# A change to a kernel

A Trainium2 kernel in raw Bass. Each change is traced through the code before it is run; then its result is given, and at the end why.

## The inputs

From the reference program:

~~~python
kernel_name = 'mk_gnn_resnorm_d4_gnn_r8_49c298'
~~~

The reference program's inputs, by name, type and shape:

~~~text
x: float32 [12500, 32]
src: int32 [412500]
dst: int32 [412500]
edge_attr_32: float32 [412500, 32]
edge_weight: float32 [412500]
L1_gnn_eps: float32 [5]
L1_gnn_W1: float32 [5, 32, 32]
L1_gnn_b1: float32 [5, 32]
L1_gnn_W2: float32 [5, 32, 32]
L1_gnn_b2: float32 [5, 32]
L2_gnn_weight: float32 [32, 32]
L3_gnn_w_src: float32 [32]
L3_gnn_w_tgt: float32 [32]
L3_gnn_gate_bias: float32 [1]
~~~

## The kernel

This version passes the check below. Parts that the changes do not touch are left out, as marked.

~~~python
from contextlib import ExitStack
import concourse.bass as bass
from concourse import mybir
F32 = mybir.dt.float32
BF16 = mybir.dt.bfloat16
I32 = mybir.dt.int32
ALU = mybir.AluOpType
ACT = mybir.ActivationFunctionType
X = mybir.AxisListType.X
P = 128
D = 32
G = 62
EC = P * G
HB = 98
NP = HB * P
BG = 14
BPC = HB // BG
SBG = 10
SBPC = -(-HB // SBG)
ROWS = P * HB
REC = D + 1
WIN = 256
YA = D + 1
BANK = 512
EPS = 1e-5
TILE = 125
# ... lines 27 to 32 stand in the diff
    def __init__(self, turn, slot):
        self.turn, self.slot = turn, slot
        self.number = 2 * turn + slot
class Block:
    layout = (BPC, BG)
    def __init__(self, turn, place):
        self.turn, self.place = turn, place
        self.per_chunk, self.n = self.layout
        self.per_turn = 2 * self.per_chunk
        self.number = self.per_turn * turn + place
        self.chunk = 2 * turn + place // self.per_chunk
        self.par = place // self.per_chunk
        self.b = place % self.per_chunk
        self.slot = place % 2
        self.h0 = self.n * self.b
        self.n = min(self.n, HB - self.h0)
        self.hs = slice(self.h0, self.h0 + self.n)
        self.across = slice(self.h0 * P, (self.h0 + self.n) * P)
    def ahead(self, k):
        past, place = divmod(self.place + k, self.per_turn)
        return type(self)(self.turn + past, place)
class SourceBlock(Block):
    layout = (SBPC, SBG)
def build_program(nc, x, src, dst, edge_attr, edge_weight, eps, w1, b1, w2, b2, w_lin, w_src, w_tgt,
                  gate_bias, out):
    N = x.shape[0]
    E = src.shape[0]
    L = eps.shape[0]
    NCH = -(-E // EC)
    TURNS = NCH // 2
    BLOCKS = NCH * BPC
    SBLOCKS = NCH * SBPC
    FULL = (NCH - 1) * EC
    LAST_P = (E - FULL) // G
    LAST_G = (E - FULL) % G
    NT = NP + 2 * P
    QUADS = E // (QUAD * TILE)
    TILES = QUAD * QUADS
    REST = N - (P - 1) * HB
    assert NCH % 2 == 0 and x.shape[1] == D and 0 < REST <= HB
    assert 96 <= LAST_P < P - 1 and LAST_G > 0 and E % (QUAD * TILE) == 0
    slot_dram = [nc.dram_tensor(f"slot_table{c}", (ROWS + EC, REC), F32, kind="Internal").ap() for c in range(NCH)]
    row_dram = nc.dram_tensor("row_table", (NCH, 2, HB, P), BF16, kind="Internal").ap()
    w_dram = nc.dram_tensor("slot_weight", (NCH, P, HB), F32, kind="Internal").ap()
    x2p_dram = nc.dram_tensor("x2_parts", (NT, 3 * D), BF16, kind="Internal").ap()
    bp_dram = nc.dram_tensor("target_parts", (NT, 4), BF16, kind="Internal").ap()
    t_dram = nc.dram_tensor("node_table", (NT, D), F32, kind="Internal").ap()
    y_dram = nc.dram_tensor("gated_table", (NT, D + 2), F32, kind="Internal").ap()
    z_dram = nc.dram_tensor("sum_table", (NT, REC), F32, kind="Internal").ap()
    with ExitStack() as ctx:
        def sb(name, shape, dt=F32, scope=ctx):
            return scope.enter_context(nc.sbuf_tensor(name, shape, dt))
        def sem(name):
            return ctx.enter_context(nc.semaphore(name))
# ... lines 87 to 104 left out
        recs = sb("recs", [P, 2, G, REC], F32, early)
# ... lines 106 to 137 left out
        before = sb("before", [P, 2, 31, HB, 2], BF16, sort)
# ... lines 139 to 180 left out
                words = small[:, :, :, :, :].rearrange("p r a n t -> p (r a n t)").bitcast(F32)
                self.w1_row = words[:, 0:P]
                self.w2_row = words[:, P:2 * P]
                self.wt = words[:, 2 * P:4 * P].rearrange("p (a g) -> p a g", a=2)
                self.inner = words[:, 4 * P:6 * P].rearrange("p (a g) -> p a g", a=2)
                self.inner2 = words[:, 6 * P:8 * P].rearrange("p (a g) -> p a g", a=2)
                self.b2_all = words[:, 8 * P:8 * P + D]
                self.vec_src = words[:, 8 * P + D:8 * P + 2 * D]
                self.vec_tgt = words[:, 8 * P + 2 * D:8 * P + 3 * D]
                self.b1_col = words[:, 9 * P:9 * P + 1]
                self.scale = words[:, 9 * P + 1:9 * P + 2]
                self.bias = words[:, 9 * P + 2:9 * P + 3]
                self.a = words[:, 10 * P:10 * P + HB]
                self.b = words[:, 11 * P:11 * P + HB]
                self.b_left = words[:, 12 * P:12 * P + HB]
                self.b_parts = words[:, 13 * P:13 * P + 2 * HB].bitcast(BF16).rearrange("p (b q) -> p b q", q=4)
        class GeneralRoom:
            def __init__(self, words):
                at = [0]
                def take(n, dt=F32):
                    at[0] += n
                    piece = words[0:TILE, at[0] - n:at[0]]
                    return piece if dt is F32 else piece.bitcast(dt)
                self.ends = take(2 * QUAD, I32).rearrange("p (a j) -> p a j", a=2)
                self.attr = take(QUAD * D).rearrange("p (j f) -> p j f", f=D)
                self.weight = take(QUAD)
                self.got, self.got2 = take(D + 2), take(D + 2)
                self.key, self.dump, self.count, self.logit, self.moved = (take(1), take(1), take(1), take(1),
                                                                           take(1))
                self.target = take(1, I32)
                self.wide, self.same, self.lower = take(TILE), take(TILE), take(TILE)
                self.msg, self.totals = take(REC), take(REC)
        gen = GeneralRoom(agg)
        room01 = NodeRoom(lo_bc, hot_d)
        room23 = NodeRoom(dl_bc, hot_d3)
        rooms = (room01, room01, room23, room23)
        grid = banks[:, :, :].rearrange("p c n -> p (c n)")[:, 0:HB * D].rearrange("p (b f) -> p b f", f=D)
        def far(bank, first, n):
            return banks[:, bank, first:first + n].bitcast(BF16).rearrange("p (h t) -> p h t", t=2)
        words_of = lambda tile: tile[:, :, :].rearrange("p h t -> p (h t)").bitcast(F32)
        far_h, far_r, far_lo, far_dl, far_d = (far(7, P, HB), far(7, 2 * P, P), far(7, 3 * P, G // 2),
                                               far(7, 3 * P + G // 2, G // 2), far(5, 0, WIN))
        groups = [range(h, min(h + 4, HB)) for h in range(0, HB, 4)]
        made, numbered, edges_in, x_in, cleared = (sem("made"), sem("numbered"), sem("edges_in"),
                                                   sem("x_in"), sem("cleared"))
        lows_made, lows_turned, base_made, base_spread, digits_made = (
            sem("lows_made"), sem("lows_turned"), sem("base_made"), sem("base_spread"), sem("digits_made"))
        hot_h_made, grouped, group_copied, prefixed, prefix_copied = (
            sem("hot_h_made"), sem("grouped"), sem("group_copied"), sem("prefixed"), sem("prefix_copied"))
        ranked, moved_made, moved_done, lodl_made, rows_turned, rows_copied = (
            sem("ranked"), sem("moved_made"), sem("moved_done"), sem("lodl_made"), sem("rows_turned"),
            sem("rows_copied"))
# ... lines 233 to 239 stand in the diff
        hot_d_made = [sem(f"hot_d_made{q}") for q in range(4)]
        gathered = [sem(f"gathered{q}") for q in range(4)]
        taken = [sem(f"taken{q}") for q in range(4)]
        first_made = {q: sem(f"first_made{q}") for q in (1, 2, 3)}
        rest_made = {q: sem(f"rest_made{q}") for q in (1, 2, 3)}
        second_made = {q: sem(f"second_made{q}") for q in (1, 2, 3)}
        msg_made = {q: sem(f"msg_made{q}") for q in (1, 2, 3)}
        summed = [sem(f"summed{q}") for q in range(4)]
        added = {q: sem(f"added{q}") for q in (0, 1, 3)}
        lo_in = [sem(f"lo_in{r}") for r in range(SBPC)]
        rec_back = [sem(f"rec_back{r}") for r in range(BPC)]
        dl_in = [sem(f"dl_in{r}") for r in range(BPC)]
        w_copied, w_out = sem("w_copied"), [sem(f"w_out{s}") for s in (0, 1)]
        chunk_in = [[sem(f"chunk_in{q}_{s}") for s in (0, 1)] for q in range(2)]
        logits_made, gated = sem("logits_made"), sem("gated")
        nodes_zeroed = sem("nodes_zeroed")
        turned = {q: sem(f"turned{q}") for q in (0, 1, 3)}
        params_cleared = {q: sem(f"params_cleared{q}") for q in (1, 2)}
        params_in = {q: sem(f"params_in{q}") for q in (1, 2)}
        tabled = sem("tabled")
        inner_made = {q: sem(f"inner_made{q}") for q in (1, 2)}
        inner_turned = {q: sem(f"inner_turned{q}") for q in (1, 2)}
        inner_copied = {q: sem(f"inner_copied{q}") for q in (1, 2)}
        hidden, rectified = sem("hidden"), sem("rectified")
        projected = {q: sem(f"projected{q}") for q in (1, 2)}
        evacuated = {q: sem(f"evacuated{q}") for q in (1, 2)}
        centred = [sem(f"centred{q}") for q in range(4)]
        rooted = [sem(f"rooted{q}") for q in range(4)]
        ready = [sem(f"ready{q}") for q in range(4)]
        stored = [sem(f"stored{q}") for q in range(4)]
        deg_made, deg_rooted = sem("deg_made"), sem("deg_rooted")
        ends_in, extra_in = lo_in[0:4], lo_in[4]
        rows_got = [[hot_t_made[j] for j in range(QUAD)], [hot_d_made[j] for j in range(QUAD)]]
        ends_got = rec_back[0:QUAD]
        tile_out = [dl_in[0:QUAD], [taken[j] for j in range(QUAD)]]
        keys_made, keys_turned = lo_in[5:7]
        same_made, tile_sum, totals_made = rec_back[4:7]
        tiles_done, z_zeroed, z_back = dl_in[4:7]
        gate_in, gate_out = chunk_in[0]
        quads_done = chunk_in[1][0]
        gen_ready = w_copied
# ... lines 281 to 286 stand in the diff
        def chunks(eng, first=0):
            with eng.Fori(first, TURNS - 1) as i:
                for slot in (0, 1):
                    yield Chunk(i, slot), False
            for slot in (0, 1):
                yield Chunk(TURNS - 1, slot), slot == 1
        def sweep(eng):
            with eng.Fori(0, TURNS - 1) as i:
                for place in range(14):
                    yield Block(i, place), 14
            for place in range(14):
                yield Block(TURNS - 1, place), 13 - place
        def source_sweep(eng):
            with eng.Fori(0, TURNS - 1) as i:
                for place in range(2 * SBPC):
                    yield SourceBlock(i, place), 2 * SBPC
            for place in range(2 * SBPC):
                yield SourceBlock(TURNS - 1, place), 2 * SBPC - 1 - place
        def straight():
            for n in range(BLOCKS):
                yield Block(n // 14, n % 14), BLOCKS - 1 - n
        def window_base(eng, entry):
            reg = eng.alloc_register(nc.get_next_instruction_name() + "_base")
            eng.load([reg], windows[0:1, bass.ds(entry, 1)])
            return eng.snap(reg, donate=True, min_val=0, max_val=NP)
        def fast_or_general(eng, fast, general):
            eng.wait_ge(flagged, 1)
            irregular = eng.value_load(flag[0:1, 0:1], min_val=0, max_val=1)
            with eng.If(irregular < 1):
                fast()
            with eng.Else():
                general()
        def node_view(table, cols):
            return table[0:NP, cols].rearrange("(l h) f -> l h f", h=HB)
        row = lambda v: v.rearrange("(a n) -> a n", a=1)
        last_layer = L - 1
        general_tables = (x, t_dram[0:N, :], t_dram[0:N, :], y_dram[0:N, :])
        block = ctx.enter_context(nc.Block())
        @block.sync
        def _(sp):
            sp.wait_ge(cleared, 2)
            for values, tile in ((src, src_n), (dst, dst_n)):
                sp.dma_start(tile[:, 0:NCH - 1, :], values[0:FULL].rearrange("(c p g) -> p c g", p=P, g=G)
                             ).then_inc(edges_in, 16)
                sp.dma_start(tile[0:LAST_P, NCH - 1, :],
                             values[FULL:FULL + LAST_P * G].rearrange("(p g) -> p g", g=G)).then_inc(edges_in, 16)
                sp.dma_start(tile[LAST_P:LAST_P + 1, NCH - 1, 0:LAST_G], row(values[E - LAST_G:E])
                             ).then_inc(edges_in, 16)
            sp.dma_start(dst_n[LAST_P:LAST_P + 1, NCH - 1, LAST_G:G], row(dst[E - (G - LAST_G):E])
                         ).then_inc(edges_in, 16)
            for p in range(LAST_P + 1, P):
                sp.dma_start(dst_n[p:p + 1, NCH - 1, :], row(dst[E - G:E])).then_inc(edges_in, 16)
            def zero_slots(number, zeroed):
                sp.dma_start(slot_dram[number][0:ROWS, :].rearrange(
                    "(p r) q -> p (r q)", p=P).rearrange("p (a w) -> p a w", a=BG),
                    zeros[:, :].unsqueeze(1).to_broadcast([P, BG, BG * REC // 2])
                ).then_inc(zeroed, 16)
            def zero_batch(j):
                sp.wait_ge(slots_zeroed[0], tables_zeroed(j - 1))
                for number in range(2 + BATCH * j, min(2 + BATCH * (j + 1), NCH)):
                    zero_slots(number, slots_zeroed[0])
            def load_recs(c):
                for k, (first, end) in enumerate(SPANS):
# ... lines 350 to 356 stand in the diff
                sp.dma_start(w_now[:, c.slot, :],
                             edge_weight[bass.ds(c.number * EC, EC)].rearrange("(p g) -> p g", g=G)
                             ).then_inc(recs_in[c.slot], 16)
            def load_last_recs(c):
                mid_row = FULL + LAST_P * G
                sp.dma_start(recs[0:LAST_P, c.slot, :, 0:D],
                             edge_attr[FULL:mid_row, :].rearrange("(p g) f -> p g f", g=G)
                             ).then_inc(recs_in[c.slot], 16)
                sp.dma_start(recs[LAST_P:LAST_P + 1, c.slot, 0:LAST_G, 0:D],
                             edge_attr[mid_row:E, :].rearrange("(p g) f -> p g f", p=1)
                             ).then_inc(recs_in[c.slot], 16)
                sp.dma_start(w_now[0:LAST_P, c.slot, :],
                             edge_weight[FULL:mid_row].rearrange("(p g) -> p g", g=G)
                             ).then_inc(recs_in[c.slot], 16)
                sp.dma_start(w_now[LAST_P:LAST_P + 1, c.slot, 0:LAST_G], row(edge_weight[mid_row:E])
                             ).then_inc(recs_in[c.slot], 16)
            for slot in (0, 1):
                zero_slots(slot, slots_zeroed[slot])
                load_recs(Chunk(0, slot))
            sp.dma_start(xs[0:P - 1, :, :], x[0:(P - 1) * HB, :].rearrange("(l h) f -> l h f", h=HB)
                         ).then_inc(x_in, 16)
            sp.dma_start(xs[P - 1:P, 0:REST, :], x[(P - 1) * HB:N, :].rearrange("(l h) f -> l h f", h=REST)
                         ).then_inc(x_in, 16)
            sp.dma_start(x2p_dram[NP:NT, :].rearrange("(a p) q -> p a q", p=P),
                         zeros[:, 0:3 * D].bitcast(BF16).rearrange("p (a q) -> p a q", a=2)
                         ).then_inc(nodes_zeroed, 16)
            with nc.allow_non_contiguous_dma(reason="rows of four"):
                sp.dma_start(bp_dram[NP:NT, :].rearrange("(a p) q -> p a q", p=P),
                             zeros[:, 0:4].bitcast(BF16).rearrange("p (a q) -> p a q", a=2)
                             ).then_inc(nodes_zeroed, 16)
            zero_batch(0)
            for number in range(2, NCH):
                c = Chunk(number // 2, number % 2)
# ... lines 390 to 396 stand in the diff
            sp.wait_ge(nodes_zeroed, 32)
            def load_params(layer):
                room = rooms[layer]
                if layer == 1:
                    sp.wait_ge(params_cleared[1], 2)
                    for q in range(4):
                        d = slice(q * D, (q + 1) * D)
                        sp.dma_start(room.w1_row[d, d], w1[last_layer, :, :]).then_inc(params_in[1], 16)
                        sp.dma_start(room.w2_row[d, d], w2[last_layer, :, :]).then_inc(params_in[1], 16)
                        sp.dma_start(room.b1_col[d, :], b1[last_layer, :].rearrange("(n a) -> n a", a=1)
                                     ).then_inc(params_in[1], 16)
                    sp.dma_start(room.b2_all, b2[last_layer:last_layer + 1, :].to_broadcast([P, D])
                                 ).then_inc(params_in[1], 16)
                    sp.dma_start(room.scale, row(eps)[:, last_layer:last_layer + 1].to_broadcast([P, 1])
                                 ).then_inc(params_in[1], 16)
                if layer == 2:
                    sp.wait_ge(params_cleared[2], 1)
                    for q in range(4):
                        d = slice(q * D, (q + 1) * D)
                        sp.dma_start(room.wt[d, 0, d], w_lin).then_inc(params_in[2], 16)
                    sp.dma_start(room.vec_src, row(w_src).to_broadcast([P, D])).then_inc(params_in[2], 16)
                    sp.dma_start(room.vec_tgt, row(w_tgt).to_broadcast([P, D])).then_inc(params_in[2], 16)
                    sp.dma_start(room.bias, row(gate_bias).to_broadcast([P, 1])).then_inc(params_in[2], 16)
            def store_out():
                sp.wait_ge(ready[3], 1)
                sp.dma_start(out[0:(P - 1) * HB, :].rearrange("(l h) f -> l h f", h=HB), xs[0:P - 1, :, :]
                             ).then_inc(stored[3], 16)
                sp.dma_start(out[(P - 1) * HB:N, :].rearrange("(l h) f -> l h f", h=REST), xs[P - 1:P, 0:REST, :]
                             ).then_inc(stored[3], 16)
                sp.wait_ge(stored[3], 32)
            def load_dl(blk):
                sp.dma_start(dl_bc[:, blk.across],
                             row_dram[bass.ds(blk.chunk, 1), 1, blk.h0:blk.h0 + BG, :]
                             .rearrange("c h r -> c (h r)").to_broadcast([P, BG * P])
                             ).then_inc(dl_in[blk.b], 16)
            def load_lo3(blk):
                sp.dma_start(lo_bc3[:, blk.b, :],
                             row_dram[bass.ds(blk.chunk, 1), 0, blk.h0:blk.h0 + BG, :]
                             .rearrange("c h r -> c (h r)").to_broadcast([P, BG * P])
                             ).then_inc(lo_in[blk.b], 16)
            def load_chunk(q, chunk, par):
                base = window_base(sp, chunk + 1)
                if q == 0:
                    sp.dma_start(x_win[:, par, :, :], x2p_dram[bass.ds(base, WIN), :].rearrange(
                        "(a p) f -> p a f", p=P)).then_inc(chunk_in[0][par], 16)
                    sp.dma_start(w_chunk[:, par, :], w_dram[bass.ds(chunk, 1), :, :].rearrange(
                        "c p h -> (c p) h")).then_inc(chunk_in[0][par], 16)
                else:
                    with nc.allow_non_contiguous_dma(reason="rows of four"):
                        sp.dma_start(b_win[:, par, :, :], bp_dram[bass.ds(base, WIN), :].rearrange(
                            "(a p) f -> p a f", p=P)).then_inc(chunk_in[1][par], 16)
            def fast():
# ... lines 449 to 457 left out
                for blk, more in sweep(sp):
                    if blk.b == 1 and more >= BPC - 1:
                        sp.wait_ge(taken[2], blk.number)
                        load_chunk(0, blk.chunk + 1, 1 - blk.par)
# ... lines 462 to 473 left out
                for blk, more in sweep(sp):
                    if blk.b == 1 and more >= BPC - 1:
                        sp.wait_ge(taken[3], blk.number)
                        load_chunk(1, blk.chunk + 1, 1 - blk.par)
# ... lines 478 to 499 left out
                    load_tiles(layer)
                    sp.wait_ge(tiles_done, layer + 1)
                    sp.dma_start(rooms[layer].hs, node_view(z_dram, slice(0, D))).then_inc(z_back, 16)
                    if layer == 2:
                        with nc.allow_non_contiguous_dma(reason="one word per node"):
                            sp.dma_start(deg[:, :].unsqueeze(2), node_view(z_dram, slice(D, D + 1))
                                         ).then_inc(z_back, 16)
                    load_params(layer)
                    if layer < 3:
                        sp.wait_ge(ready[layer], 1)
                    if layer < 2:
                        sp.dma_start(node_view(t_dram, slice(0, D)), xs[:, :, :]).then_inc(stored[layer], 16)
                        sp.wait_ge(stored[layer], 16)
                    if layer == 2:
                        sp.dma_start(node_view(y_dram, slice(0, D)), room23.hs).then_inc(stored[2], 16)
                        with nc.allow_non_contiguous_dma(reason="one word per node"):
                            sp.dma_start(node_view(y_dram, slice(D, D + 1)), room23.a.unsqueeze(2)
                                         ).then_inc(stored[2], 16)
                            sp.dma_start(node_view(y_dram, slice(D + 1, D + 2)), room23.b.unsqueeze(2)
                                         ).then_inc(stored[2], 16)
                        sp.wait_ge(stored[2], 48)
                store_out()
            fast_or_general(sp, fast, general)
        @block.gpsimd
        def _(pool):
            pool.memset(ident[:, :], 0.0).then_inc(made, 1)
            pool.memset(ones[:, :], 1.0).then_inc(made, 1)
            pool.memset(below[:, :], 1.0).then_inc(made, 1)
            pool.memset(earlier[:, :, :], 1.0).then_inc(made, 1)
            pool.wait_ge(made, 4)
            pool.affine_select(out=ident[:, :], in_=ident[:, :], compare_op=ALU.not_equal, fill=1.0,
                               base=0, pattern=[[-1, P]], channel_multiplier=1).then_inc(numbered, 1)
            pool.affine_select(out=below[:, :], in_=below[:, :], compare_op=ALU.is_gt, fill=0.0,
                               base=0, pattern=[[1, P]], channel_multiplier=-1).then_inc(numbered, 1)
            pool.affine_select(out=earlier[:, :, :], in_=earlier[:, :, :], compare_op=ALU.is_gt, fill=0.0,
                               base=0, pattern=[[1, G], [0, P]], channel_multiplier=-1).then_inc(numbered, 1)
            for tile, pattern, base, mult in (
                    (part_col[:, 0:1], [[0, 1]], 0, 1), (part_col[:, 1:2], [[0, 1]], 1, 1),
                    (part_col[:, 2:3], [[0, 1]], 1 + P, 1), (iota_h[:, :, :], [[1, HB], [0, 2]], 0, 0),
                    (iota_r[:, :, :], [[1, P], [0, 2]], 0, 0), (iota_d[:, :, :], [[1, WIN], [0, 2]], 1, 0), (edge_no[:, :], [[1, G]], 0, G)):
                pool.iota(tile, pattern=pattern, base=base, channel_multiplier=mult,
                          allow_small_or_imprecise_dtypes=True).then_inc(numbered, 1)
            def scatter_chunk(c, loads):
                pool.wait_ge(ranked, c.number + 1)
                pool.wait_ge(recs_in[c.slot], 16 * (len(SPANS) + 1) * c.turn + 16 * loads)
                if c.turn == 0:
                    pool.wait_ge(slots_zeroed[c.slot], 16)
                else:
                    pool.wait_ge(slots_zeroed[0], tables_zeroed((c.number - 2) // BATCH))
                pool.tensor_copy(idx_now[:, c.slot, :], idx[:, c.number, :]).then_inc(staged, 1)
                pool.tensor_copy(recs[:, c.slot, :, D], w_now[:, c.slot, :]).then_inc(staged, 1)
                pool.wait_ge(staged, 2 * c.number + 2)
# ... lines 552 to 566 stand in the diff
                pool.affine_select(out=gen.lower, in_=ones[0:TILE, 0:TILE], compare_op=ALU.is_gt, fill=0.0,
                                   base=0, pattern=[[-1, TILE]], channel_multiplier=1).then_inc(gen_ready, 1)
                pool.iota(gen.dump, pattern=[[0, 1]], base=NP, channel_multiplier=1,
                          allow_small_or_imprecise_dtypes=True).then_inc(gen_ready, 1)
                for layer in range(4):
                    table = general_tables[layer]
                    cols = table.shape[1]
                    half, past = layer // 2, 16 * QUADS * (layer % 2)
                    if layer:
                        pool.wait_ge(stored[layer - 1], 48 if layer == 3 else 16)
                    pool.wait_ge(z_zeroed, 16 * (layer + 1))
                    with pool.Fori(0, QUADS) as t:
                        wait_alone(pool, ends_in[layer], 32 * t + 32)
                        for j in range(QUAD):
                            near = 1 if layer == 2 else 0
                            pool.indirect_dma_start(
                                out=gen.got[:, 0:cols], out_offset=None, in_=table,
                                in_offset=bass.IndirectOffsetOnAxis(ap=gen.ends[:, near, j:j + 1], axis=0)
                            ).then_inc(rows_got[half][j], 16)
                            if layer == 3:
                                pool.indirect_dma_start(
                                    out=gen.got2[:, 0:cols], out_offset=None, in_=table,
                                    in_offset=bass.IndirectOffsetOnAxis(ap=gen.ends[:, 1, j:j + 1], axis=0)
                                ).then_inc(ends_got[j], 16)
                            wait_alone(pool, totals_made, QUAD * t + (TILES * layer + j + 1))
                            pool.indirect_dma_start(
                                out=z_dram, out_offset=bass.IndirectOffsetOnAxis(ap=gen.target, axis=0),
                                in_=gen.totals, in_offset=None, compute_op=ALU.add).then_inc(tile_out[half][j], 16)
                            wait_alone(pool, tile_out[half][j], 16 * t + (past + 16))
                        pool.sem_inc(quads_done, 1)
                    pool.sem_inc(tiles_done, 1)
            fast_or_general(pool, fast, general)
        across = lambda v: v.unsqueeze(2).to_broadcast([P, HB, D])
        along = lambda v: v.unsqueeze(1).to_broadcast([P, HB, D])
        @block.vector
        def _(dve):
            v = nc.vector
            v.memset(src_n[96:P, NCH - 1, :], 1 << 21)
            v.memset(zeros[:, :], 0.0)
            dve.drain().then_inc(cleared, 1)
            v.memset(xs[:, :, :], 0.0)
            v.memset(eps_col[:, :], EPS)
            v.memset(windows[:, :], NP)
            v.memset(most[:, :], 0.0)
            v.memset(band[:, :], 0.0)
            dve.drain().then_inc(cleared, 1)
            v.memset(band[:, P - 1:P], 1.0)
            dve.wait_ge(numbered, 10)
            v.tensor_copy(banks[:, 7, P:P + HB], words_of(iota_h))
            v.tensor_copy(banks[:, 7, 2 * P:3 * P], words_of(iota_r))
            v.tensor_copy(ident_bf[:, :], ident[:, :])
            v.tensor_tensor(stack[:, :], ident[:, 0:D], ident[:, D:2 * D], ALU.add)
# ... lines 619 to 694 left out
            for c, last in chunks(dve):
                if not last:
                    make_hot_h(Chunk(c.turn + c.slot, 1 - c.slot))
# ... lines 698 to 824 left out
            def add_sums(q, table, before_chunk, par, seen):
# ... lines 826 to 829 left out
                v.tensor_tensor(nodes_of, nodes_of, banks[0:3 * D, 6 + par, 0:WIN], ALU.add).then_inc(added[q], 1)
# ... lines 831 to 833 left out
            def sum_sources():
# ... lines 835 to 840 left out
                for blk, more in source_sweep(dve):
# ... lines 842 to 844 left out
                    if blk.b == 1:
                        add_sums(0, agg, blk.chunk, 1 - blk.par, blk.number + 1)
                add_sums(0, agg, NCH, 1, SBLOCKS + 2)
                dve.drain().then_inc(added[0], 1)
            def sum_edges():
# ... lines 850 to 861 left out
                for blk, more in sweep(dve):
# ... lines 863 to 871 left out
                    if blk.b == 1:
                        add_sums(1, agg, blk.chunk, 1 - blk.par, blk.number + 1)
# ... lines 874 to 877 left out
            def sum_targets():
                def take(blk):
                    dve.wait_ge(gathered[2], blk.number + 3)
                    dve.wait_ge(chunk_in[0][blk.par], 32 * blk.turn + 32)
                    v.tensor_tensor(total3[:, blk.slot], banks[:, 7, 0:BG * D].rearrange("p (g f) -> p g f", f=D),
                                    w_chunk[:, blk.par, blk.h0:blk.h0 + BG].unsqueeze(2).to_broadcast([P, BG, D]),
# ... lines 884 to 915 left out
            def sum_gated():
# ... lines 917 to 942 left out
                for blk, more in sweep(dve):
# ... lines 944 to 954 left out
                    if blk.b == 1:
                        add_sums(3, agg3, blk.chunk, 1 - blk.par, blk.number + 1)
# ... lines 957 to 960 left out
            def fast():
                dve.wait_ge(moved_done, NCH + 1)
                for slot in (0, 1):
                    dve.wait_ge(rows_out[slot], 16 * (TURNS + 1))
# ... lines 965 to 978 left out
            def general():
                dve.wait_ge(moved_done, NCH + 1)
                for slot in (0, 1):
                    dve.wait_ge(rows_out[slot], 16 * (TURNS + 1))
# ... lines 983 to 1036 left out
        def _(act):
# ... lines 1038 to 1053 left out
            def copy_moved(c):
# ... lines 1055 to 1058 left out
                act.wait_ge(rows_out[c.slot], 16 * c.turn + 16)
# ... lines 1060 to 1065 left out
            for c, last in chunks(act):
                if not last:
                    copy_prefixes(Chunk(c.turn + c.slot, 1 - c.slot))
                copy_moved(c)
            for slot in (0, 1):
                act.wait_ge(rows_out[slot], 16 * (TURNS + 1))
# ... lines 1072 to 1082 left out
                    s.copy(room.inner[0:m, g % 2, :], banks[0:m, g % 2, 0:P]).then_inc(inner_copied[layer], 1)
                if layer == 2:
                    act.wait_ge(deg_made, 1)
                    s.activation(dis[:, :], dis[:, :], ACT.Sqrt).then_inc(deg_rooted, 1)
                    for g in range(len(groups)):
                        copy_rows(g)
                if layer == 1:
                    copy_rows(0)
                    for g in range(len(groups)):
                        if g + 1 < len(groups):
                            copy_rows(g + 1)
                        act.wait_ge(hidden, g + 1)
                        if g >= 2:
                            act.wait_ge(projected[1], g - 1)
                        m = len(groups[g]) * D
                        s.activation(room.inner2[0:m, g % 2, :], banks[0:m, 2 + g % 2, 0:P], ACT.Relu,
                                     bias=room.b1_col[0:m, :]).then_inc(rectified, 1)
                root(layer)
            def load_lo(blk):
                act.dma_start(lo_bc[:, blk.across],
                              row_dram[bass.ds(blk.chunk, 1), 0, blk.hs, :]
                              .rearrange("c h r -> c (h r)").to_broadcast([P, blk.n * P])
                              ).then_inc(lo_in[blk.b], 16)
            def load_rec(blk):
                act.dma_start(rec_in[:, blk.b, :, :].rearrange("p g q -> p (g q)"),
                              slot_dram[blk.chunk][0:ROWS, :]
                              .rearrange("(p h) q -> p h q", h=HB)[:, blk.h0:blk.h0 + BG, :]
                              .rearrange("p g q -> p (g q)")).then_inc(rec_back[blk.b], 16)
            def sum_sources():
                first = SourceBlock(0, 0)
                for k in range(SBPC):
                    load_lo(first.ahead(k))
                for blk, more in source_sweep(act):
                    act.wait_ge(gathered[0], blk.number + 3)
                    act.wait_ge(summed[0], blk.number + 1)
                    for j, n in ((0, 5), (1, blk.n - 5)):
                        s.copy(msg[:, blk.slot, 5 * j:5 * j + n, :].rearrange("p g f -> p (g f)"),
                               banks[:, 2 * blk.slot + j, 0:3 * D * n]).then_inc(taken[0], 1)
                    if more >= SBPC:
                        load_lo(blk.ahead(SBPC))
            def sum_edges():
                def make_first(blk):
                    act.wait_ge(taken[1], blk.number + 1)
                    act.wait_ge(summed[1], blk.number + 1)
                    s.activation(msg[:, blk.slot, :, 0:D], total[:, blk.slot], ACT.Relu).then_inc(first_made[1], 1)
                def keep_weight(blk):
                    if blk.b == 0:
                        act.wait_ge(w_out[blk.par], 16 * blk.turn + 16)
                    s.copy(w_col[:, blk.par, blk.h0:blk.h0 + BG], rec_in[:, blk.b, :, D]).then_inc(w_copied, 1)
                    act.wait_ge(w_copied, blk.number + 1)
                    if blk.b == BPC - 1:
                        act.dma_start(w_dram[bass.ds(blk.chunk, 1), :, :].rearrange("c p h -> (c p) h"),
# ... lines 1135 to 1141 stand in the diff
                for k in range(BPC):
                    load(first.ahead(k))
                make_first(first)
                for blk, more in straight():
                    if more >= 1:
                        make_first(blk.ahead(1))
                    keep_weight(blk)
                    if more >= BPC:
                        load(blk.ahead(BPC))
                    act.wait_ge(rest_made[1], blk.number + 1)
                    s.copy(msg[:, blk.slot, :, D:2 * D], left[:, blk.slot]).then_inc(second_made[1], 1)
                for slot in (0, 1):
                    act.wait_ge(w_out[slot], 16 * (TURNS + 1))
            def sum_targets():
                def make_first(blk):
                    act.wait_ge(taken[2], blk.number + 1)
                    act.wait_ge(summed[2], blk.number + 1)
                    s.copy(msg_z[:, blk.slot, :, 0:D], total3[:, blk.slot]).then_inc(first_made[2], 1)
                make_first(Block(0, 0))
                for blk, more in sweep(act):
                    if more >= 1:
                        make_first(blk.ahead(1))
                    act.wait_ge(rest_made[2], blk.number + 1)
                    s.copy(msg_z[:, blk.slot, :, D + 1:2 * D + 1], left3[:, blk.slot]).then_inc(second_made[2], 1)
            def sum_gated():
                def make_gate(blk):
                    act.wait_ge(logits_made, blk.number + 1)
                    s.activation(gate[:, blk.slot, :], logit[:, blk.slot, :], ACT.Sigmoid).then_inc(gated, 1)
                def make_first(blk):
                    act.wait_ge(taken[3], blk.number + 1)
                    act.wait_ge(summed[3], blk.number + 1)
                    s.copy(msg3[:, blk.slot, :, 0:D], total3[:, blk.slot]).then_inc(first_made[3], 1)
                first = Block(0, 0)
                make_gate(first)
                make_first(first)
                make_gate(first.ahead(1))
                for blk, more in sweep(act):
                    if more >= 1:
                        make_first(blk.ahead(1))
                    act.wait_ge(rest_made[3], blk.number + 1)
                    s.copy(msg3[:, blk.slot, :, D:2 * D], left3[:, blk.slot]).then_inc(second_made[3], 1)
                    if more >= 2:
                        make_gate(blk.ahead(2))
            def fast():
                act.wait_ge(parts_made, 1)
                sum_sources()
                root(0)
                act.wait_ge(ready[0], 1)
                sum_edges()
                nodes(1)
                act.wait_ge(ready[1], 1)
                sum_targets()
# ... lines 1194 to 1206 left out
        def _(pe):
# ... lines 1208 to 1250 left out
            for c, last in chunks(pe):
                if not last:
                    count_before(Chunk(c.turn + c.slot, 1 - c.slot))
# ... lines 1254 to 1264 left out
            def nodes(layer):
# ... lines 1266 to 1274 left out
                def turn(g):
# ... lines 1276 to 1289 left out
                turn(0)
                for g in range(len(groups)):
                    if g + 1 < len(groups):
                        turn(g + 1)
# ... lines 1294 to 1310 left out
            def sum_block(q, blk, rows, hot):
# ... lines 1312 to 1314 left out
                for g in range(blk.n):
                    mm = t.matmul(banks[0:3 * D, 6 + blk.par, 0:WIN], rows[:, blk.slot, g, :],
# ... lines 1317 to 1352 left out
            def sum_targets():
# ... lines 1354 to 1357 left out
                def gather(blk):
                    pe.wait_ge(hot_t_made[2], 2 * blk.number + 2)
                    pe.wait_ge(chunk_in[0][blk.par], 32 * blk.turn + 32)
                    for g in range(BG):
                        for k in (0, 1):
                            for q in range(3):
                                mm = t.matmul(banks[:, 7, D * g:D * g + D], hot_td[:, blk.slot, k, slots_of(blk, g)],
                                              x_win[:, blk.par, k, q * D:(q + 1) * D], start=(k == 0 and q == 0),
# ... lines 1366 to 1386 left out
            def sum_gated():
                def gather(blk):
                    pe.wait_ge(hot_t_made[3], 3 * blk.number + 3)
                    pe.wait_ge(chunk_in[1][blk.par], 16 * blk.turn + 16)
                    for g in range(BG):
# ... lines 1392 to 1395 left out
                        for k in (0, 1):
                            mm = t.matmul(banks[:, blk.slot, at + YA:at + 36], hot_td[:, blk.slot, k, slots_of(blk, g)],
                                          b_win[:, blk.par, k, 0:3], start=(k == 0), stop=(k == 1))
# ... lines 1399 to 1457 left out
~~~

## The check

Each version is built for the chip and then run in the instruction-level simulator with its race detector on. The run must end, and the outputs must be finite and agree with the reference within bounds. A version can fail by a data race, a semaphore race, a deadlock, NaN or inf, wrong values, a read of memory that it has not written, or a refusal by the build. The simulator fills memory that was never written with NaN and refuses most reads of bytes that still belong to an earlier tile. The race detector takes semaphore waits and drains, with what follows from them, as order. Queue order serves between TensorE's matmuls and transposes, except in the row-tile case below; on another engine it does not order a compute instruction's write after an earlier compute instruction's read, whatever the distance. It also counts as data races, when nothing orders them, two engines on one PSUM bank and 32-partition quadrant, reads included; two matmuls from different row tiles of one tiling mode into one bank and quadrant; and two Pool instructions in which different Q7 cores both read or both write the same 16 partitions, the cores being counted from each operand's start partition. A wait on an engine's compute instruction covers its earlier compute instructions. Most reads of SBUF or PSUM bytes last written under another tensor's name are refused, padding included.

## Change 1, to the kernel above

~~~diff
--- before.py
+++ after.py
@@ -27,6 +27,7 @@
 QUAD = 4
 FILLS = 16
 RUN = 8
+RUNS = (32, 30)
 SPANS = ((0, 16), (16, 32), (32, 48), (48, 62))
 BATCH = 8
 class Chunk:
@@ -233,7 +234,7 @@
         rows_out = [sem(f"rows_out{s}") for s in (0, 1)]
         recs_in = [sem(f"recs_in{s}") for s in (0, 1)]
         slots_zeroed = [sem(f"slots_zeroed{s}") for s in (0, 1)]
-        scattered = [sem(f"scattered{s}") for s in (0, 1)]
+        scattered = [[sem(f"scattered{s}_{odd}") for odd in (0, 1)] for s in (0, 1)]
         staged, spent = sem("staged"), sem("spent")
         worst_made, worst_summed, flagged = sem("worst_made"), sem("worst_summed"), sem("flagged")
         hot_t_made = [sem(f"hot_t_made{q}") for q in range(4)]
@@ -281,6 +282,9 @@
         before_used, parts_made, passed = sem("before_used"), sem("parts_made"), sem("passed")
         def tables_zeroed(j):
             return 16 + 16 * min(BATCH * (j + 1), NCH - 2)
+        def wait_scattered(eng, slot, times):
+            for odd in (0, 1):
+                eng.wait_ge(scattered[slot][odd], 16 * RUNS[odd] * times)
         def wait_alone(eng, semaphore, value):
             eng.wait_ge(semaphore, value)
             eng.sem_inc(passed, 1)
@@ -350,7 +354,7 @@
                     if c.turn and end < G:
                         sp.wait_ge(spent, (len(SPANS) - 1) * (c.number - 2) + k + 1)
                     elif c.turn:
-                        sp.wait_ge(scattered[c.slot], 16 * G * c.turn)
+                        wait_scattered(sp, c.slot, c.turn)
                     sp.dma_start(recs[:, c.slot, first:end, 0:D],
                                  edge_attr[bass.ds(c.number * EC, EC), :].rearrange(
                                      "(p g) f -> p g f", g=G)[:, first:end, :]).then_inc(recs_in[c.slot], 16)
@@ -390,7 +394,7 @@
                 if number < NCH - 1:
                     load_recs(c)
                 else:
-                    sp.wait_ge(scattered[c.slot], 16 * G * c.turn)
+                    wait_scattered(sp, c.slot, c.turn)
                     load_last_recs(c)
                 if BATCH * (number - 1) + 2 < NCH:
                     zero_batch(number - 1)
@@ -552,15 +556,18 @@
                 for g in range(G):
                     pool.indirect_dma_start(
                         out=slot_dram[c.number], out_offset=bass.IndirectOffsetOnAxis(ap=idx_now[:, c.slot, g:g + 1], axis=0),
-                        in_=recs[:, c.slot, g, :], in_offset=None).then_inc(scattered[c.slot], 16)
-                    if g % RUN == RUN - 1:
-                        pool.wait_ge(scattered[c.slot], 16 * (G * c.turn + g + 1))
-                    if g + 1 in (16, 32, 48):
+                        in_=recs[:, c.slot, g, :], in_offset=None).then_inc(scattered[c.slot][g // RUN % 2], 16)
+                    if g == RUN - 1 and c.number:
+                        wait_scattered(pool, 1 - c.slot, (c.number + 1) // 2)
+                    elif g % RUN == RUN - 1 and g > RUN:
+                        odd, run = (g // RUN - 1) % 2, (g // RUN - 1) // 2
+                        pool.wait_ge(scattered[c.slot][odd], 16 * (RUNS[odd] * c.turn + RUN * (run + 1)))
+                    if g + 1 in (24, 40, 56):
                         pool.sem_inc(spent, 1)
             for number in range(NCH):
                 scatter_chunk(Chunk(number // 2, number % 2), 4 if number == NCH - 1 else len(SPANS) + 1)
             for slot in (0, 1):
-                pool.wait_ge(scattered[slot], 16 * G * TURNS)
+                wait_scattered(pool, slot, TURNS)
             def fast():
                 pool.wait_ge(flagged, 1)
             def general():
@@ -1135,7 +1142,7 @@
                                       w_col[:, blk.par, :]).then_inc(w_out[blk.par], 16)
                 def load(blk):
                     if blk.b == 0:
-                        act.wait_ge(scattered[blk.par], 16 * G * blk.turn + 16 * G)
+                        wait_scattered(act, blk.par, blk.turn + 1)
                     load_rec(blk)
                     load_lo(blk)
                 first = Block(0, 0)
~~~

### Trace

1. The hunks, in order.
   - `RUNS = (32, 30)` is a new constant.
   - `scattered` becomes two semaphores per slot instead of one, two more in all.
   - `wait_scattered(eng, slot, times)` waits on both at `16 * RUNS[odd] * times`.
   - SP's wait in `load_recs` and its wait before `load_last_recs` go through the helper.
   - In `scatter_chunk` the increment goes to `scattered[c.slot][g // RUN % 2]`. The wait lags one run, and `spent` is raised at g+1 = 24, 40, 56 instead of 16, 32, 48.
   - Pool's final wait and the Activation queue's wait in `load` use the helper.
   - Buffers behind these: `recs`, `idx_now`, `w_now`, `slot_dram`. No shape changes.

2. Do the constants match the increments? G = 62 and RUN = 8 give runs 0 to 7, starting at g = 0, 8, 16, 24, 32, 40, 48, 56. The last run has six members, 56 to 61. Even runs 0, 2, 4, 6 hold 32 DMAs. Odd runs 1, 3, 5, 7 hold 8 + 8 + 8 + 6 = 30. Each DMA adds 16, so one chunk adds 512 and 480. `16 * RUNS[odd] * times` is the exact total after `times` chunks of that slot.

3. First trip, chunk 0, slot 0, turn 0.
   - g = 7: `c.number` is 0, and the `elif` needs `g > RUN`, which is false. No wait.
   - g = 15: `g // RUN - 1` = 0, so odd = 0, run = 0, wait even ≥ 128.
   - g = 23: index 1, odd sem ≥ 128.
   - g = 31: index 2, even ≥ 256. g = 39: index 3, odd ≥ 256.
   - g = 47: index 4, even ≥ 384. g = 55: index 5, odd ≥ 384.
   - g = 61 leaves runs 6 and 7 in flight.

4. Can a later DMA's partial increments meet one of these waits? The Trainium skill's DMA page warns that two DMAs in flight on one semaphore can fill an intermediate count, and only a full count is proof. At g = 15 the even semaphore has had only run 0 issued, 8 DMAs, and the target is 8 × 16. Run 1 sits on the other semaphore, and run 2 is issued from g = 16, behind the wait. At g = 47 the even one has had runs 0, 2, 4, which is 24 × 16 = 384, again everything issued. Run 6 follows that wait, and run 7 follows the wait at g = 55. So every wait asks for all that has been issued on its semaphore.

5. Chunk boundary. In chunk 1, slot 1, g = 7 calls `wait_scattered(pool, 0, 1)`: 512 and 480 on slot 0, chunk 0 complete. In chunk 2 it is slot 1, times (2+1)//2 = 1, chunk 1 complete. In chunk 3 it is slot 0, times 2, chunks 0 and 2. For a middle chunk 10 it is slot 1, times 5, chunks 1, 3, 5, 7, 9. Before chunk 2 puts its first increment on slot 0, Pool has passed chunk 1's g = 7, so slot 0 stands exactly at 512 and 480. At g = 15 of chunk 2 the target is 16 × (32 + 8) = 640, which is 512 + 128. Parity restarts cleanly.

6. Does `spent` still mean that a span of `recs` is free? SP waits for `3 * (number - 2) + k + 1` before overwriting spans (0,16), (16,32), (32,48). The first increment comes at g = 23, in program order after the wait on run 1. Run 0 was waited for at g = 15, so g = 0 to 15 have landed. The second comes at g = 39, after run 3, with run 2 covered at g = 31: g = 0 to 31. The third comes at g = 55, after run 5, with run 4 covered at g = 47: g = 0 to 47. Had the old points 16, 32, 48 stayed, run 1 would still be reading; the shift to 24, 40, 56 removes exactly that hazard. Three increments per chunk still fit `len(SPANS) - 1`.

7. The last span, (48,62), and `w_now` are written by SP after `wait_scattered(sp, c.slot, c.turn)`. For chunk 2 that is 512 and 480 on slot 0. Could chunk 2's own increments help to meet it? Pool holds chunk 2 at `recs_in[c.slot]`, whose full total needs the load that follows this SP wait, so no. For the last chunk the explicit wait precedes every load of `load_last_recs`.

8. Pool's own writes: `tensor_copy(idx_now[:, c.slot, :]...)` and the column D of `recs`. Older readers are the DMAs of chunk number−2. Pool waited for all of them at g = 7 of chunk number−1, and again through `recs_in`. The lagging runs left in flight at a chunk boundary use the other slot. The new overlap does not reach these bytes.

9. Destination writes. More scatters are now unordered: two runs inside a chunk, 6 + 8 + 8 = 22 at a boundary. Chunks have separate `slot_dram[c.number]` tensors. Inside a chunk, eight scatters of a run were already unordered; distinct rows across g depend on how `idx` is made, in lines left out. Zeroing of the table is waited for before the first scatter, as the unchanged `slots_zeroed` lines show.

10. Is the ring overrun? Each scatter has 128 rows of 132 contiguous bytes, about 9 descriptors per engine per side. 22 of them make some 198 per engine. A side with 16 partitions of 16 KiB and 16-byte descriptors would hold 16384, or 1024 per engine. By this estimate there is room.

11. Activation's `load`: at b = 0 of a chunk it waits on both parities for `blk.turn + 1`. For chunk 0 that is 512 and 480. If Pool is already further on, increments beyond 512 were issued only after Pool saw the earlier turn complete, so the wait cannot be met by a later chunk's increments instead. The last two chunks cover all scatters, as does Pool's final wait. Whatever reuses `recs` afterwards keeps the same order; its allocation is in lines left out.

12. Deadlock? SP for chunk n needs Pool to reach g = 55 of chunk n−2, then only DMA completions. Pool's new waits depend solely on DMAs already issued on its own queue. No cycle arises, even for chunk 2, where SP waits on chunk 0.

13. Build matters. Each printed use of `scattered` now indexes two levels. A use in a left-out line would fail on a list, but none can be seen. The printed semaphores counted by hand come to 144 before and 146 after, below the 256 on the core, of which some are reserved. Values per semaphore are about half of the old ones.

14. Weighing: no fault is found in counts, order or progress. The riskiest new access is SP's overwrite of span (0,16) while a lagging run might still read it. It is closed by `if g + 1 in (24, 40, 56)` standing after the wait for run 1 at g = 23. What remains is the unseen lines and the larger number of DMAs in flight. The forecast is a pass.

Verdict before the run: it passes the check (chance of passing: 88 in 100).

### Result

The version passed the check. It also gave the right result on a Trainium2 chip.

## Why change 1 passed

A near version failed with a semaphore race:

~~~text
SemaphoreRace: Pool (I-1419) waits for semaphore $127 scattered0 >= 128, which can be met by Pool (I-1372) (incremented it to 16), Pool (I-1375) (incremented it to 32), Pool (I-1378) (incremented it to 48), Pool (I-1381) (incremented it to 64), Pool (I-1384) (incremented it to 80), Pool (I-1387) (incremented it to 96), Pool (I-1390) (incremented it to 112), Pool (I-1393) (incremented it to 128) and also by Pool (I-1396) (incremented it to 144), Pool (I-1399) (incremented it to 160), Pool (I-1402) (incremented it to 176), Pool (I-1405) (incremented it to 192), Pool (I-1408) (incremented it to 208), Pool (I-1411) (incremented it to 224), Pool (I-1414) (incremented it to 240), Pool (I-1417) (in [cut]
~~~

From that version to this one (the hunks that bear on the fault; 3 others are left out):

~~~diff
--- before.py
+++ after.py
@@ -27,6 +27,6 @@
 QUAD = 4
 FILLS = 16
-STEP = 8
-LATE = 8
+RUN = 8
+RUNS = (32, 30)
 SPANS = ((0, 16), (16, 32), (32, 48), (48, 62))
 BATCH = 8
@@ -235,5 +235,5 @@
         recs_in = [sem(f"recs_in{s}") for s in (0, 1)]
         slots_zeroed = [sem(f"slots_zeroed{s}") for s in (0, 1)]
-        scattered = [sem(f"scattered{s}") for s in (0, 1)]
+        scattered = [[sem(f"scattered{s}_{odd}") for odd in (0, 1)] for s in (0, 1)]
         staged, spent = sem("staged"), sem("spent")
         worst_made, worst_summed, flagged = sem("worst_made"), sem("worst_summed"), sem("flagged")
@@ -283,4 +283,7 @@
         def tables_zeroed(j):
             return 16 + 16 * min(BATCH * (j + 1), NCH - 2)
+        def wait_scattered(eng, slot, times):
+            for odd in (0, 1):
+                eng.wait_ge(scattered[slot][odd], 16 * RUNS[odd] * times)
         def wait_alone(eng, semaphore, value):
             eng.wait_ge(semaphore, value)
@@ -554,13 +557,16 @@
                     pool.indirect_dma_start(
                         out=slot_dram[c.number], out_offset=bass.IndirectOffsetOnAxis(ap=idx_now[:, c.slot, g:g + 1], axis=0),
-                        in_=recs[:, c.slot, g, :], in_offset=None).then_inc(scattered[c.slot], 16)
-                    if g % STEP == STEP - 1 and g >= LATE:
-                        pool.wait_ge(scattered[c.slot], 16 * (G * c.turn + g + 1 - LATE))
-                    if g + 1 in (16, 32, 48):
+                        in_=recs[:, c.slot, g, :], in_offset=None).then_inc(scattered[c.slot][g // RUN % 2], 16)
+                    if g == RUN - 1 and c.number:
+                        wait_scattered(pool, 1 - c.slot, (c.number + 1) // 2)
+                    elif g % RUN == RUN - 1 and g > RUN:
+                        odd, run = (g // RUN - 1) % 2, (g // RUN - 1) // 2
+                        pool.wait_ge(scattered[c.slot][odd], 16 * (RUNS[odd] * c.turn + RUN * (run + 1)))
+                    if g + 1 in (24, 40, 56):
                         pool.sem_inc(spent, 1)
             for number in range(NCH):
                 scatter_chunk(Chunk(number // 2, number % 2), 4 if number == NCH - 1 else len(SPANS) + 1)
             for slot in (0, 1):
-                pool.wait_ge(scattered[slot], 16 * G * TURNS)
+                wait_scattered(pool, slot, TURNS)
             def fast():
                 pool.wait_ge(flagged, 1)
~~~

The tightest place is the lagging wait in `scatter_chunk`. At g = 15 Pool waits for run 0 while run 1 is also in flight.

The near version waited on the one `scattered[c.slot]` for `16 * (G * c.turn + g + 1 - LATE)`. At g = 15, turn 0, that is 16 × 8 = 128, with sixteen DMAs issued. The message shows the first eight Pool increments reaching 128 and later ones, I-1396 onward, able to meet the same wait.

Here `.then_inc(scattered[c.slot][g // RUN % 2], 16)` puts neighbouring runs on different semaphores. Each target then equals everything issued on its semaphore: 128 at g = 15 and 23, 256 at 31 and 39, 384 at 47 and 55. At a chunk boundary the `wait_scattered(pool, 1 - c.slot, (c.number + 1) // 2)` at g = 7 drains the other slot to multiples of 512 and 480.

`spent` moved to 24, 40, 56, each after the wait that completes the span it releases. The deciding rule comes from the message, and the Trainium skill's DMA page supports it: when two DMAs in flight share a semaphore, a partial count does not prove that the earlier one landed.

The trace in hindsight. Step 4 decided it: every target equals all that has been issued on that semaphore. Steps 5 and 6 close the boundary and the span release; their numbers recount correctly, as do 32, 30 and 22, and 144 to 146 for the semaphores.

Step 12 is false in "needs Pool to reach g = 55 of chunk n−2, then only DMA completions". The span (48,62) waits through `wait_scattered`, so Pool must have issued all 62 scatters, through g = 61. Pool can still do so, and no cycle arises.

Step 9 left row distinctness to unseen lines, step 10 estimated the ring room, step 11 left the reuse of `recs` open, and step 13 left unseen uses of `scattered` open. The passing check and the correct chip result settle these for the inputs run.

To carry over. When a DMA wait is made to lag behind issue, check at each wait that every increment issued so far on that semaphore is either counted in the target or ordered after the counted ones, across chunk boundaries too, and that buffer-free signals move back with the lag.
